# A change to a kernel

A Trainium2 kernel in raw Bass. Each change is traced through the code before it is run; then its result is given, and at the end why.

## The inputs

From the reference program:

~~~python
kernel_name = 'mk_adaln_attn_ffn_d1_seqx_r4_13d50c'
~~~

The reference program's inputs, by name, type and shape:

~~~text
x: float32 [2, 1024, 256]
cond_1024: float32 [2, 256]
mask_SxS_bk0: bool [1024, 1024]
L0_cond_score_w: float32 [256, 1]
L0_cond_score_b: float32 [1]
L0_attn_rms_w: float32 [256]
L0_attn_in_proj: float32 [256, 1024]
L0_attn_conv_w: float32 [512, 4]
L0_attn_conv_b: float32 [512]
L0_attn_x_proj: float32 [512, 48]
L0_attn_dt_w: float32 [16, 512]
L0_attn_dt_b: float32 [512]
L0_attn_A_log: float32 [512, 16]
L0_attn_D: float32 [512]
L0_attn_out_proj: float32 [512, 256]
L0_cond2_Wq: float32 [256, 256]
L0_cond2_Wk: float32 [256, 256]
L0_cond2_Wv: float32 [256, 256]
L0_cond2_Wt: float32 [256, 256]
L0_cond2_Wo: float32 [256, 256]
L0_ffn_w1_w: float32 [1024, 256]
L0_ffn_w1_s: float32 [1024]
L0_ffn_w2_w: float32 [1024, 256]
L0_ffn_w2_s: float32 [1024]
L0_ffn_h1_w: float32 [1024, 1024]
L0_ffn_h1_s: float32 [1024]
L0_ffn_h2_w: float32 [1024, 1024]
L0_ffn_h2_s: float32 [1024]
L0_ffn_w3_w: float32 [256, 1024]
L0_ffn_w3_s: float32 [256]
~~~

## The kernel

This version passes the check below. Parts that the changes do not touch are left out, as marked.

~~~python
import numpy as np
import concourse.bass as bass
from concourse import mybir
from concourse.alu_op_type import AluOpType as ALU
from contextlib import ExitStack
F32 = mybir.dt.float32
U8 = mybir.dt.uint8
I32 = mybir.dt.int32
ACT = mybir.ActivationFunctionType
AX = mybir.AxisListType
P = 128
B, S, DM = 2, 1024, 256
DI, NS, DR, KC = 512, 16, 16, 4
NH, HE = 16, 16
HID = 1024
KD = DM // P
CT = DI // P
T = 512
NT = T // P
HALVES = S // T
NCH = B * HALVES
NG = B * S // P
GB = S // P
KH = HID // P
QR = 32
# ... lines 26 to 32 stand in the diff
_at = 0
for _name, _n in (("rms_w", KD), ("conv_w", CT * KC), ("conv_b", CT), ("A_log", CT * NS), ("D", CT),
                  ("score_w", KD), ("cond", KD * B), ("score_b", 1), ("dt_one", 1), ("w1_s", KH), ("w2_s", KH), ("h1_s", KH),
                  ("h2_s", KH), ("w3_s", KD)):
    VEC[_name] = (_at, _at + _n)
    _at += _n
NVEC = _at
BROWS = 2
BSLOTS = 3
RING = 4
PIECES = NS // BROWS
PROLOGUE = {3: [("T", 0), ("T", 1)], 4: [("I", 0)], 5: [("I", 1)], 6: [("V", 0)], 8: [("V", 1)], 9: [("I", 2)], 10: [("I", 3)], 12: [("V", 2)],
            14: [("V", 3)], 16: [("X", 0)], 19: [("XT", 0), ("D", 0)], 20: [("D", 1)], 21: [("D", 2)], 22: [("D", 3)],
# ... lines 46 to 72 left out
def all_slots():
    head = [("T", 0, k) for k in range(KD)] + [("F", 0, 0)] + [("I", 0, m) for m in EARLY_I] + [("V", 0, m) for m in range(HEAD_CONV, CT)]
    head += [("X", 0, 0)] + [("D", 0, m) for m in range(CT)] + [("XT", 0, 0)]
    beside = [[] for _ in range(2 * NCH * NS)]
    for c in range(NCH):
        at = 2 * c * NS
# ... lines 79 to 83 left out
        else:
            for h, jobs in epilogue_slots(c - 1).items():
                beside[at + h] += jobs
        if c + 1 < NCH:
            for h, jobs in prologue_slots(c + 1).items():
                beside[at + h] += jobs
# ... lines 90 to 98 left out
    last = NCH - 1
# ... lines 100 to 106 left out
BATCH_STEPS = [f"{x}{i}" for i in range(GB // 2) for x in ("turn_x", "turn_x_out")]
# ... lines 108 to 121 left out
def turned(n, i):
    return NT * n + (LAST_TURNED if n == NCH * NS - 1 else TURNED).index(i) + 1
# ... lines 124 to 135 left out
        ("S", 1, 0): 3, ("MT", 1, 0): 2, ("W12", 0, 0): 3, ("WT", 0, 0): 3, ("H", 1, 0): 3, ("HT", 1, 0): 1,
        ("H", 2, 0): 3, ("HT", 2, 0): 1}
WARM_ZEROS = 8
WARM_HEAD = {"mag": 2, "V": 2, "X": 3}
def build(nc, x, w_in, w_out, w_x, w_dt, wq, wqT, wk, wvT, wtT, woT, w_outT, f1, f2, fh1, fh2, f3, mask, w1_s, w2_s, h1_s, h2_s, w3_s, vecs, consts, out):
    ctx = ExitStack()
    with ctx:
        def sb(name, shape, dt=F32):
            return ctx.enter_context(nc.sbuf_tensor(name, shape, dt))
        def sem(name):
            return ctx.enter_context(nc.semaphore(name))
        xt = sb("xt", [P, NG, DM])
        x1T = sb("x1T", [P, KD, S])
# ... lines 149 to 155 stand in the diff
        diag = sb("diag", [P, CT * KC * P])
        diagD = sb("diagD", [P, CT, P])
        xr = sb("xr", [P, CT * (T + KC - 1)])
        par = [sb(f"par{i}", [P, 4, CT * T]) for i in range(2)]
        scanmem = sb("scanmem", [P, BSLOTS * BROWS * T + RING * CT * T])
# ... lines 161 to 167 stand in the diff
        ss = sb("ss", [P, NG])
        cnt = sb("cnt", [P, NG])
        keep = sb("keep", [P, NG])
        keep1 = sb("keep1", [P, NG])
        scl = sb("scl", [P, NG])
        lnv = sb("lnv", [P, NG])
        fr = sb("fr", [P, 3, B])
        eps = sb("eps", [P, 1])
        half_b = sb("half_b", [P, CT])
        half_w = sb("half_w", [P, CT * KC])
        zero = sb("zero", [P, CT, KC - 1])
        tpD = sb("tpD", [P, KD, B, NH])
        u = sb("u", [P, KD, B * NH])
        a_sb = sb("a_sb", [P, GB, QR])
        wou = sb("wou", [P, CT, QR])
        g_sb = sb("g_sb", [P, KD, NH])
        qD = sb("qD", [P, KD, NH])
        r_sb = sb("r_sb", [P, KD, QR])
# ... lines 186 to 188 left out
        z_sb = sb("z_sb", [P, KD, QR])
# ... lines 190 to 197 left out
        ident = con[:, 0:P]
        bm = con[:, P:P + 2 * NH].rearrange("p (k h) -> p k h", k=KD)
        sel = con[:, P + 2 * NH:]
        sel_head, sel_w12, sel_h = sel[:, 0:NH], sel[:, P:P + 2 * NQ], sel[:, P + 2 * NQ:P + 2 * NQ + 2 * B]
        sel_batch = sel[:, P + 2 * NQ + 2 * B:]
        sel_same = sel[:, 0:P]
        a_x = wou[:, :, NH:QR]
        pT = a_sb
        def v(name):
            lo, hi = VEC[name]
            return vec[:, lo:hi]
        def xi(n):
            return par[n % 2][:, 0, :].rearrange("p (m t) -> p m t", m=CT)
# ... lines 211 to 216 left out
        def for_pool(n):
            room = xnT if n // NS == NCH - 1 else sm[:, :].rearrange("p (a t) -> p a t", t=T)
            return room[:, pool_sums(n) % 2, :]
        def scaling(n):
            return par[n % 2][:, 1, 0:NT * P].rearrange("p (i t) -> p i t", i=NT)
        win = wi[:, :].rearrange("p (k o) -> p k o", k=KD)
        Bb = scanmem[:, 0:BSLOTS * BROWS * T].rearrange("p (r t) -> p r t", t=T)
        hb = scanmem[:, BSLOTS * BROWS * T:].rearrange("p (r m t) -> p r m t", r=RING, m=CT)
# ... lines 225 to 253 left out
        last_slot = scanmem[:, BSLOTS * BROWS * T + (RING - 1) * CT * T:]
        scale_w12, scale_h1, scale_h2 = (last_slot[:, i * 512:(i + 1) * 512] for i in range(3))
        ff = last_slot[:, 3 * 512:3 * 512 + 2 * KH * QR].rearrange("p (a m q) -> p a m q", a=2, m=KH)
# ... lines 257 to 261 left out
        dA = ctx.enter_context(nc.psum_tensor("dA", [P, 2, T], F32))
        hT = ctx.enter_context(nc.psum_tensor("hT", [P, 2, DI], F32))
        yacc = ctx.enter_context(nc.psum_tensor("yacc", [P, 2, DI], F32))
        pp = ctx.enter_context(nc.psum_tensor("pp", [P, 2, 512], F32))
        brow = nc.dram_tensor("brow", [NCH, NS, T], F32, kind="Internal").ap()
        s_vec, s_w, s_aw, s_mrow, s_wout = sem("vec_in"), sem("w_in"), sem("aw_in"), sem("mrow_in"), sem("w_outT_in")
# ... lines 268 to 271 left out
        brow_out, out_done, gout_done = sem("brow_out"), sem("out_done"), sem("general_out_done")
# ... lines 273 to 326 left out
        def step(eng, b, name, i=None):
            if i is None:
                at = batch_base(b) + BATCH_STEPS.index(name)
                if at:
                    eng.wait_ge(chain, at)
# ... lines 332 to 337 left out
                ins.then_inc(self.s, 1)
                self.n += 1
                return self.n
            def after(self, n=None):
                self.eng.wait_ge(self.s, self.n if n is None else n)
        @block.sync
        def _(sp):
            def load_x(c):
                g = c * NT
                sp.dma_start(xt[:, g:g + NT, :], x[g * P:(g + NT) * P, :].rearrange("(g p) d -> p g d", p=P)).then_inc(s_x[c], 16)
            load_x(0)
            load_x(1)
            sp.dma_start(vec[:, :], vecs).then_inc(s_vec, 16)
            sp.dma_start(con[:, :], consts).then_inc(s_vec, 16)
            sp.dma_start(win, w_in.rearrange("(k p) o -> p k o", p=P)).then_inc(s_w, 16)
            sp.dma_start(wx[:, :, :], w_x.rearrange("(m p) o -> p m o", p=P)).then_inc(s_w, 16)
            sp.dma_start(wdt[:, :], w_dt).then_inc(s_w, 16)
            load_x(2)
            load_x(3)
            for i, w in enumerate((wq, wqT, wk, wvT, woT)):
                sp.dma_start(aw[:, i, :, :], w.rearrange("(k p) o -> p k o", p=P)).then_inc(s_aw, 16)
            sp.dma_start(wt, wtT.rearrange("(k p) o -> p k o", p=P)).then_inc(s_aw, 16)
            sp.dma_start(wo[:, :, :], w_out.rearrange("(m p) o -> p m o", p=P)).then_inc(s_aw, 16)
            for q in range(NQ):
# ... lines 362 to 369 stand in the diff
                        sp.wait_ge(bx_ready, 2 * BROWS * (piece - BSLOTS + 1))
                    if piece == PIECES + BSLOTS:
                        sp.wait_ge(ranked, 3)
                        sp.dma_start(woutT, w_outT.rearrange("(k p) o -> p k o", p=P)).then_inc(s_wout, 16)
                    slot = piece % BSLOTS
                    src = brow[n:n + 1, j * BROWS:(j + 1) * BROWS, :].to_broadcast([P, BROWS, T])
                    sp.dma_start(Bb[:, slot * BROWS:(slot + 1) * BROWS, :], src).then_inc(bb_in[slot], 16)
            wait_full(sp, ("Z", NCH - 1, 3))
            sp.dma_start(W1, f1.rearrange("(k p) o -> p k o", p=P)).then_inc(s_ff1, 16)
            sp.dma_start(W2, f2.rearrange("(k p) o -> p k o", p=P)).then_inc(s_ff2, 16)
            sp.dma_start(W3, f3.rearrange("(k p) o -> p k o", p=P)).then_inc(s_ff3, 16)
            wait_full(sp, ("O", NCH - 2, 1))
            sp.dma_start(w3_row, w3_s.to_broadcast([P, DM])).then_inc(s_ff3, 16)
            sp.dma_start(H1, fh1.rearrange("(k p) o -> p k o", p=P)).then_inc(s_ffh1, 16)
            sp.wait_ge(hT_ready, NCH * NS * NT)
            for rows_, w in ((scale_w12[0:2 * QR, :], w1_s), (scale_w12[2 * QR:, :], w2_s)):
                for half in range(2):
                    sp.dma_start(rows_[half * QR:(half + 1) * QR, :], w[:, half * 512:(half + 1) * 512].to_broadcast([QR, 512])).then_inc(s_scales, 16)
            for rows_, w in ((scale_h1, h1_s), (scale_h2, h2_s)):
                for half in range(2):
                    sp.dma_start(rows_[half * 2 * QR:(half + 1) * 2 * QR, :], w[:, half * 512:(half + 1) * 512].to_broadcast([2 * QR, 512])).then_inc(s_scales, 16)
# ... lines 391 to 395 left out
            for g, tiles, made, count_ in ((0, 2, out_ready, 1), (2, 2, out_ready, 2), (NT, NT, out_ready, 3), (3 * NT, NT, pool_out_ready, 1), (2 * NT, NT, out_ready, 4)):
# ... lines 397 to 411 left out
        def _(pe):
            mm = nc.tensor.matmul
            def job_F(job, o):
                pe.wait_ge(s_vec, 32)
                for b in range(B):
                    for k in range(KD):
                        c0 = VEC["cond"][0] + k * B + b
                        last = mm(o[:, b:b + 1], vec[:, c0:c0 + 1].to_broadcast([P, P]), v("score_w")[:, k:k + 1], start=k == 0, stop=k == KD - 1)
                return last
            def job_TP(job, o):
                pe.wait_ge(s_aw, 16 * 7)
                cond = v("cond").rearrange("p (k b) -> p k b", k=KD)
                for m in range(KD):
                    for k in range(KD):
                        last = mm(o[:, m * B:(m + 1) * B], wt[:, k, m * P:(m + 1) * P], cond[:, k, :], start=k == 0, stop=k == KD - 1)
                return last
            def job_U(job, o):
                wait_read(pe, ("TP", 0, 0))
                for k in range(KD):
                    for m in range(KD):
                        last = mm(o[:, k * B * NH:(k + 1) * B * NH], aw[:, 0, m, k * P:(k + 1) * P], tpD[:, m, :, :], start=m == 0, stop=m == KD - 1)
                return last
            def job_T(job, o):
                _, n, k = job
                if n == 0:
# ... lines 437 to 439 left out
                    for i in range(NT):
                        last = nc.tensor.transpose(o[:, i * P:(i + 1) * P], xt[:, i, k * P:(k + 1) * P], ident)
                    return last
                pe.wait_ge(scaling_ready, NT * n)
                for i in range(NT):
                    last = mm(o[:, i * P:(i + 1) * P], xt[:, n * NT + i, k * P:(k + 1) * P], scaling(n)[:, i, :], start=True, stop=True)
                return last
            def in_proj(n, o, col):
                wait_read(pe, ("T", n, 1))
                for k in range(KD):
                    last = mm(o, win[:, k, col:col + P], xnT[:, k, :], start=k == 0, stop=k == KD - 1)
                return last
            def job_I(job, o):
                _, n, m = job
                if n == 0 and m == EARLY_I[0]:
                    wait_read(pe, ("T", n, 0))
                    pe.wait_ge(s_w, 48)
                return in_proj(n, o, m * P)
            def job_Z(job, o):
# ... lines 459 to 461 left out
                return in_proj(n, o, DI + m * P)
            def job_V(job, o):
                _, n, m = job
                if n:
                    pe.wait_ge(tap_ready, CT * (n - 1) + m + 1)
                    for k in range(KC - 1):
                        last = mm(o, dg[:, m, k, :], xr3[:, m, k:k + T], start=False, stop=k == KC - 2, skip_group_check=True)
                    return last
                wait_read(pe, ("I", n, m))
                pe.wait_ge(halo_ready, n + 1)
                if m == HEAD_CONV:
                    pe.wait_ge(diag_ready, CT * KC + CT)
                for k in range(KC):
                    last = mm(o, dg[:, m, k, :], xr3[:, m, k:k + T], start=k == 0, stop=k == KC - 1)
                return last
            def job_X(job, o):
                _, n, _ = job
                for m in range(CT):
                    if m in ended_by_vector(n):
                        wait_read(pe, ("V", n, m))
                    elif n:
# ... lines 483 to 501 stand in the diff
                return mm(o[:, m * P:(m + 1) * P], src, ident, start=False, stop=last, is_transpose=True, skip_group_check=True)
            def job_Y(job, o):
                _, e, i = job
                n = NS * (e + 1) - 1
                pe.wait_ge(mac_done, vector_sums(n, i))
                if i == 3 and by_pool(n):
                    pe.wait_ge(pool_sum_done, pool_sums(n))
                if e < NCH - 1:
                    for m in range(CT):
                        skip(o, e, i, m, m == 0)
                for m in range(CT):
                    last = add_turned(o, m, yTd[:, e % 2, i // 2, m * P:(m + 1) * P], True)
                return last
            def job_O(job, o):
# ... lines 516 to 518 left out
                for i in range(1 if e == NCH - 1 else 2):
# ... lines 520 to 525 left out
                    for m in range(CT):
                        last = mm(o[:, i * DM:(i + 1) * DM], dx(e)[:, m, t0:t0 + P], wo[:, m, :], start=m == 0, stop=m == CT - 1)
                return last
            def job_OU(job, o):
                pe.wait_ge(s_wout, 16)
                for m in range(CT):
                    for k in range(KD):
                        last = mm(o[:, m * NH:(m + 1) * NH], woutT[:, k, m * P:(m + 1) * P], u[:, k, NH:2 * NH], start=k == 0, stop=k == KD - 1)
                return last
            def job_AP(job, o):
# ... lines 536 to 539 left out
                for m in range(CT):
                    last = mm(o[m * QR:(m + 1) * QR, :], wou[:, m, :], dx(e)[:, m, :], start=True, stop=True, tile_position=(0, m * QR))
                return last
            def job_AT(job, o):
                wait_read(pe, ("AP", 1, 0))
                for i in range(NT):
                    last = mm(o[:, i * NH:(i + 1) * NH], apart[:, i * P:(i + 1) * P], sel_head, start=True, stop=True)
# ... lines 547 to 559 left out
            def turn_rows(o, e, j):
                for k in range(KD):
                    for i in range(2):
                        g = e * NT + j + 2 * i
                        last = nc.tensor.transpose(o[:, (2 * k + i) * P:(2 * k + i + 1) * P], xt[:, g, k * P:(k + 1) * P], ident)
# ... lines 565 to 572 left out
            def rows_times_u(o, b, h):
                for i in range(NT):
                    for k in range(KD):
                        t0 = h * T + i * P
                        last = mm(o[:, i * NH:(i + 1) * NH], x1T[:, k, t0:t0 + P], u[:, k, b * NH:(b + 1) * NH], start=k == 0, stop=k == KD - 1)
                return last
            def heads_by_rows(o, w, first, tiles):
                for i in range(tiles):
                    q = i % NQ * QR
                    last = mm(o[q:q + QR, 0:DM], w[:, i, :], xt[:, first + i, :], start=i < NQ, stop=i + NQ >= tiles, tile_position=(0, q))
                return last
            def features_up(o, src):
                for k in range(KD):
                    last = mm(o[:, k * NH:(k + 1) * NH], src[:, k * P:(k + 1) * P], sel_head, start=True, stop=True)
                return last
            def rows_by_heads(b, o, w):
                for k in range(KD):
                    for i in range(GB):
                        last = mm(o[:, k * NH:(k + 1) * NH], xt[:, b * GB + i, k * P:(k + 1) * P], w[:, i, 0:NH], start=i == 0, stop=i == GB - 1)
                return last
            def weight_by_heads(o, w, src):
                for m in range(KD):
                    for k in range(KD):
                        last = mm(o[:, m * NH:(m + 1) * NH], aw[:, w, k, m * P:(m + 1) * P], src[:, k, :], start=k == 0, stop=k == KD - 1)
                return last
            def job_G(job, o):
                _, b, h = job
                if (b, h) == (1, 1):
                    wait_read(pe, ("AT", 1, 0))
                    for i in range(NT):
# ... lines 603 to 605 left out
                return heads_by_rows(o, a_sb[:, h * NT:(h + 1) * NT, :], b * GB + h * NT, NT)
# ... lines 607 to 615 left out
            def job_S(job, o):
# ... lines 617 to 620 left out
                for k in range(KD):
                    for q in range(NQ):
                        last = mm(o[q * QR:(q + 1) * QR, 0:QT], r_sb[:, k, :], x1T[:, k, q * QT:(q + 1) * QT], start=k == 0, stop=k == KD - 1, tile_position=(0, q * QR))
                return last
            def job_MT(job, o):
                wait_read(pe, ("S", job[1], 0))
                return nc.tensor.transpose(o[:, 0:P], st_neg.to_broadcast([P, P]), ident)
            def job_PT(job, o):
                pe.wait_ge(p_ready, job[1] + 1)
                for i in range(QT // P):
                    last = nc.tensor.transpose(o[:, i * P:(i + 1) * P], p_q[:, i * P:(i + 1) * P], ident)
                return last
            def job_LT(job, o):
                pe.wait_ge(share_ready, job[1] + 1)
                return mm(o[:, 0:1], sel_same, st_share, start=True, stop=True)
            def job_YV(job, o):
                wait_read(pe, ("PT", job[1], 0))
                for i in range(QT // P):
                    for q in range(NQ):
                        last = mm(o[q * QR:(q + 1) * QR, 0:DM], pT[:, i * NQ + q, :], xt[:, job[1] * GB + q * QT // P + i, :], start=i == 0, stop=i == QT // P - 1,
                                  tile_position=(0, q * QR))
# ... lines 642 to 648 left out
            def job_WO(job, o):
                wait_read(pe, ("VV", job[1], 0))
                for m in range(KD):
                    for k in range(KD):
                        last = mm(o[:, m:m + 1], aw[:, 4, k, m * P:(m + 1) * P], ov[:, k:k + 1], start=k == 0, stop=k == KD - 1)
                return last
            def turned_back(o, chosen, halves, whole):
                n = chosen.shape[1]
                pe.wait_ge(half_row, halves)
                for c in range(NQ):
                    if c == NQ // 2:
                        wait_read(pe, whole)
                    last = mm(o[:, c * n:(c + 1) * n], row[:, c * P:(c + 1) * P], chosen, start=True, stop=True)
                return last
            def job_W12(job, o):
# ... lines 664 to 667 left out
                for k in range(KD):
                    for j in range(NQ):
                        w, half = (W1, W2)[j // 2], j % 2
                        last = mm(o[j * QR:(j + 1) * QR, :], z_sb[:, k, :], w[:, k, half * 512:(half + 1) * 512], start=k == 0, stop=k == KD - 1,
                                  tile_position=(0, j * QR))
# ... lines 673 to 675 left out
            def job_FL(job, o):
                pe.wait_ge(flag_row, 1)
                return nc.tensor.transpose(o[0:1, 0:P], flag[:, 0:1], ident)
            def job_H(job, o):
# ... lines 680 to 683 left out
                for i in range(KH // 2):
                    for j in range(NQ):
                        half, k = j // 2, 2 * i + j % 2
                        last = mm(o[j * QR:(j + 1) * QR, :], ff[:, layer - 1, k, :], w[:, k, half * 512:(half + 1) * 512], start=i == 0, stop=i == KH // 2 - 1,
                                  tile_position=(0, j * QR))
# ... lines 689 to 691 left out
            def job_W3(job, o):
                wait_read(pe, ("HT", 2, 0))
                pe.wait_ge(s_ff3, 32)
                for i in range(KH // NQ):
                    for j in range(NQ):
                        k = NQ * i + j
                        last = mm(o[j * QR:(j + 1) * QR, 0:DM], ff[:, 0, k, :], W3[:, k, :], start=i == 0, stop=i == KH // NQ - 1, tile_position=(0, j * QR))
                return last
            def job_FB(job, o):
                wait_read(pe, ("W3", 0, 0))
                return mm(o[:, 0:DM], sel_batch[:, job[1]:job[1] + 1].to_broadcast([P, P]), row3, start=True, stop=True)
            jobs = dict(OU=job_OU, AP=job_AP, AT=job_AT, RX=job_RX, AX=job_AX, F=job_F, TP=job_TP, U=job_U, T=job_T, I=job_I, Z=job_Z, V=job_V, X=job_X, XT=job_XT, D=job_D, Y=job_Y,
                        O=job_O, R=job_R, A=job_A, G=job_G, GT=job_GT, M=job_M, RR=job_RR, S=job_S, MT=job_MT, PT=job_PT, LT=job_LT, YV=job_YV, YT=job_YT,
                        VV=job_VV, WO=job_WO, W12=job_W12, WT=job_WT, FL=job_FL, H=job_H, HT=job_HT, W3=job_W3, FB=job_FB)
            def keep_warm(products, dst=dA[:, 0, 0:P]):
                for _ in range(products):
                    mm(dst, ident, ident, start=True, stop=True)
            def wait_free(job):
                q = INDEX[job]
                name, n, m = job
                if n == 0 and name == "I":
                    if m < 2:
                        wait_read(pe, (("T", 0, 1), ("F", 0, 0))[m])
# ... lines 715 to 724 left out
            def transposes(n, i):
# ... lines 726 to 737 left out
                for m in range(CT):
                    last = nc.tensor.transpose(hT[:, i % 2, m * P:(m + 1) * P], hb[:, n % RING, m, i * P:(i + 1) * P], ident)
# ... lines 740 to 759 left out
            def last_transposes(i, ms):
# ... lines 761 to 765 left out
                for m in ms:
                    pe.wait_ge(scan_done, CT * n + m + 1)
                    last = nc.tensor.transpose(turned_bank(n, i)[:, m * P:(m + 1) * P], hb[:, n % RING, m, i * P:(i + 1) * P], ident)
                if ms[-1] == CT - 1:
                    last.then_inc(hT_ready, 1)
            def squares_turned(b, dst):
                for i in range(GB):
                    last = nc.tensor.transpose(dst[:, i // 4, (i % 4) * P:(i % 4 + 1) * P], ss[:, b * GB + i:b * GB + i + 1].to_broadcast([P, P]), ident)
                last.then_inc(mag_pe, 1)
            pe.wait_ge(pads_zero, 1)
            zeros = a_sb[:, :, :].rearrange("p i h -> p (i h)")
            for _ in range(WARM_ZEROS):
                mm(hT[:, 1, 0:GB * QR], zeros[:, 0:P], zeros, start=True, stop=True)
            for k in range(KD):
                run(("T", 0, k))
# ... lines 781 to 788 left out
            for i in range(NT):
                last = nc.tensor.transpose(hT[:, 0, i * P:(i + 1) * P], scl[:, i:i + 1].to_broadcast([P, P]), ident)
# ... lines 791 to 835 left out
            for job in TAIL:
                run(job)
                if job == ("FB", 0, 0):
                    mm(hT[:, 0, 0:DM], sel_batch[:, 1:2].to_broadcast([P, P]), row3, start=True, stop=True).then_inc(row_made, 1)
                keep_warm(WARM.get(job, 0))
            def general_batch(b):
                def did(ins):
                    ins.then_inc(chain, 1)
                for j in range(GB // 2):
                    step(pe, b, f"turn_x{j}")
                    for k in range(KD):
                        for i in range(2):
                            last = nc.tensor.transpose(pp[:, 0, (2 * k + i) * P:(2 * k + i + 1) * P], xt[:, b * GB + 2 * j + i, k * P:(k + 1) * P], ident)
                    did(last)
                step(pe, b, "a")
                for i in range(GB):
                    for k in range(KD):
                        last = mm(pp[:, 0, i * NH:(i + 1) * NH], x1T[:, k, i * P:(i + 1) * P], u[:, k, b * NH:(b + 1) * NH], start=k == 0, stop=k == KD - 1)
# ... lines 854 to 860 left out
                for j in range(2):
                    step(pe, b, f"s{j}")
                    for k in range(KD):
                        last = mm(pp[0:NH, 0, :], r_sb[:, k, 0:NH], x1T[:, k, j * 512:(j + 1) * 512], start=k == 0, stop=k == KD - 1)
                    did(last)
                for j in range(GB // 2):
                    step(pe, b, f"v{j}")
                    for i in range(2):
                        for k in range(KD):
                            t0 = (2 * j + i) * P
                            last = mm(pp[:, 0, i * DM:(i + 1) * DM], x1T[:, k, t0:t0 + P], aw[:, 3, k, :], start=k == 0, stop=k == KD - 1)
                    did(last)
                with pe.Fori(0, GB) as t:
                    for h in range(NH):
                        step(pe, b, f"row{h}", t)
                        for j in range(2):
                            last = mm(hT[:, j, :], ident[0:NH, h:h + 1].to_broadcast([NH, P]), sm[0:NH, j * 512:(j + 1) * 512], start=True, stop=True)
                        did(last)
                        step(pe, b, f"turn{h}", t)
                        for i in range(GB):
                            last = nc.tensor.transpose(yacc[:, i // 4, (i % 4) * P:(i % 4 + 1) * P], gsc[:, i * P:(i + 1) * P], ident)
                        did(last)
                        step(pe, b, f"pv{h}", t)
                        for i in range(GB):
                            last = mm(dA[:, 0, h * HE:(h + 1) * HE], gpT[:, i, :], gv[:, i, h * HE:(h + 1) * HE], start=i == 0, stop=i == GB - 1)
                        did(last)
                    step(pe, b, "turn_o", t)
                    for k in range(KD):
                        last = nc.tensor.transpose(pp[:, 0, k * P:(k + 1) * P], go[:, k * P:(k + 1) * P], ident)
                    did(last)
                    def layer(dst, w, src, outs_, ins_):
                        for m in range(outs_):
                            for k in range(ins_):
                                last = mm(dst(m), w[:, k, m * P:(m + 1) * P], src[:, k, :], start=k == 0, stop=k == ins_ - 1)
# ... lines 895 to 913 left out
                    for k in range(KD):
                        last = nc.tensor.transpose(pp[:, 1, k * P:(k + 1) * P], gf3[:, k, :], ident)
# ... lines 916 to 922 left out
        def _(act):
# ... lines 924 to 927 left out
            def ev_U(job, o):
                return A(u[:, :, :], o[:, 0:KD * B * NH].rearrange("p (k j) -> p k j", k=KD), ACT.Copy)
            def ev_T(job, o):
# ... lines 931 to 933 left out
                return A(xnT[:, k, :], o, ACT.Copy, scale=v("rms_w")[:, k:k + 1])
            def ev_I(job, o):
                _, n, m = job
                if m == 0:
                    if n:
                        act.wait_ge(conv_ready, HEAD_CONV)
                    if n % HALVES == 0:
                        wait_full(act, ("V", n - 1, 3))
                        A(xr3[:, :, 0:KC - 1], zero[:, :, :], ACT.Copy).then_inc(halo_ready, 1)
                    else:
# ... lines 944 to 946 left out
                        A(xr3[:, :, 0:KC - 1], xr3[:, :, T:T + KC - 1], ACT.Copy).then_inc(halo_ready, 1)
                    act.wait_ge(halo_ready, n + 1)
                if n == 0:
                    return A(xr3[:, m, KC - 1:], o, ACT.Copy)
                A(xr3[:, m, KC - 1:], o, ACT.Copy)
                A(o, o, ACT.Copy, scale=v("conv_w")[:, m * KC + KC - 1:m * KC + KC]).then_inc(tap_ready, 1)
                return None
            def ev_V(job, o):
                _, n, m = job
                if n >= 2:
                    wait_full(act, ("Y", n - 2, 3))
                    act.wait_ge(red_done, 2 * NS * (n - 1))
                if n == 0 and m == HEAD_CONV:
                    act.wait_ge(half_ready, 1)
                A(xi(n)[:, m, :], o, ACT.Identity, bias=half_b[:, m:m + 1], scale=0.5)
                if m not in ended_by_vector(n):
                    A(delta(n)[:, m, :], o, ACT.Tanh, bias=half_b[:, m:m + 1], scale=0.5).then_inc(freed(job), 1)
                    return None
                A(o, o, ACT.Tanh, bias=half_b[:, m:m + 1], scale=0.5).then_inc(product_tanh_ready, 1)
                return None
            def ev_X(job, o):
# ... lines 968 to 981 stand in the diff
            def ev_Z(job, o):
                _, n, m = job
                if n >= 2:
                    wait_read(act, ("Y", n - 2, 3))
                    wait_read(act, ("Y", n - 2, 1))
                    act.wait_ge(gated, 2 * (n - 1))
                A(gate(n)[:, m, :], o, ACT.Tanh, scale=0.5).then_inc(tanh_ready, 1)
                return None
            def ev_D(job, o):
                _, n, m = job
                A(delta(n)[:, m, :], o, ACT.Abs).then_inc(abs_ready, 1)
                return None
            def first_softplus(pair):
# ... lines 995 to 1005 left out
                A(d, d, ACT.Ln, bias=1.0).then_inc(head_sp_ready, 1)
            def softplus(n, m):
# ... lines 1008 to 1010 left out
                A(delta(n)[:, m, :], delta(n)[:, m, :], ACT.Ln, bias=1.0).then_inc(sp_ready, 1)
            def ev_R(job, o):
# ... lines 1013 to 1018 left out
                return A(dst, o.rearrange("p (k i t) -> p k i t", k=KD, i=2), ACT.Copy)
            def ev_OU(job, o):
                return A(wou[:, :, 0:NH], o[:, 0:CT * NH].rearrange("p (m h) -> p m h", m=CT), ACT.Copy, scale=0.5)
            def ev_AP(job, o):
                wait_read(act, ("PT", 0, 0))
                return A(apart, o, ACT.Copy)
            def ev_RX(job, o):
                return ev_R(("R", NCH - 1, job[2]), o)
            def ev_A(job, o):
# ... lines 1028 to 1030 left out
                return A(a_sb[:, h * NT:(h + 1) * NT, 0:NH], o[:, 0:NT * NH].rearrange("p (i h) -> p i h", i=NT), ACT.Copy)
            def ev_GT(job, o):
                return A(g_sb[:, :, :], o[:, 0:KD * NH].rearrange("p (k h) -> p k h", k=KD), ACT.Copy)
            def ev_RR(job, o, scale=-HE ** -0.5):
                return A(r_sb[:, :, 0:NH], o[:, 0:KD * NH].rearrange("p (k h) -> p k h", k=KD), ACT.Copy, scale=scale)
            def softmax(b):
                wait_read(act, ("S", b, 0))
                A(p_q, p_q, ACT.Exp, bias=st_neg, scale=-1.0, accum_out=st_sum).then_inc(p_ready, 1)
            def quarter_weight(b):
                wait_read(act, ("MT", b, 0))
                own.mark(A(st_w, st_neg, ACT.Exp, bias=st_top, scale=-1.0))
                act.wait_ge(p_ready, b + 1)
                own.after()
                A(st_share, st_sum, ACT.Copy, scale=st_w).then_inc(share_ready, 1)
            def ev_PT(job, o):
                quarter_weight(job[1])
                return A(pT[:, :, :], o[:, 0:GB * QR].rearrange("p (i h) -> p i h", i=GB), ACT.Copy)
            def ev_YV(job, o):
                wait_read(act, ("LT", job[1], 0))
                A(st_c, st_recip, ACT.Copy, scale=st_w).then_inc(c_ready, 1)
                act.wait_ge(c_ready, job[1] + 1)
                return A(y_row, o[:, 0:DM], ACT.Copy, scale=st_c)
            def ev_YT(job, o):
                return A(yv[:, :, :], o[:, 0:KD * NH].rearrange("p (k h) -> p k h", k=KD), ACT.Copy)
            def ev_WO(job, o):
                return A(z_sb[:, :, job[1]], o[:, 0:KD], ACT.Copy)
            def ev_HT(job, o):
                dst = ff[:, job[1] % 2, :, 0:B].rearrange("p (h c) b -> p c h b", h=2)
                return A(dst, o[:, 0:KH * B].rearrange("p (c h b) -> p c h b", c=NQ, h=2), ACT.Gelu)
            evs = dict(OU=ev_OU, AP=ev_AP, RX=ev_RX, HT=ev_HT, U=ev_U, T=ev_T, I=ev_I, V=ev_V, X=ev_X, XT=ev_XT, Z=ev_Z, D=ev_D, R=ev_R, A=ev_A, GT=ev_GT, RR=ev_RR,
# ... lines 1061 to 1079 left out
            def square(g):
                if g % NT == 0 or (g < GB and g % NT == 1):
                    act.wait_ge(s_x[g // NT], 16)
# ... lines 1083 to 1088 left out
            A(xr3[:, :, 0:KC - 1], zero[:, :, :], ACT.Copy).then_inc(halo_ready, 1)
            for k in range(KD):
                read(("T", 0, k))
            def rstd(b):
# ... lines 1093 to 1096 left out
                gs = slice(b * GB, (b + 1) * GB)
                own.mark(A(lnv[:, gs], ss[:, gs], ACT.Ln, bias=eps[:, :], scale=1.0 / DM))
# ... lines 1099 to 1106 left out
            A(scl_0, hT[:, 0, :], ACT.Copy).then_inc(scl_row, 1)
# ... lines 1108 to 1119 left out
            for i in range(2):
                A(magrow[:, i * 512:(i + 1) * 512], hT[:, i, :], ACT.Copy).then_inc(mag_act, 1)
# ... lines 1122 to 1134 left out
            def mul_step(n, i):
# ... lines 1136 to 1140 left out
                A(hc[:, e % 2, :], turned_bank(n, i), ACT.Copy, scale=CTs[:, c % 2, i, s:s + 1]).then_inc(mul_done, 1)
            def pool_mul_step(n):
                c, s = n // NS, n % NS
                if by_pool(n):
# ... lines 1145 to 1147 left out
                    A(for_pool(n), hT[:, 1, :], ACT.Copy, scale=CTs[:, c % 2, 3, s:s + 1]).then_inc(pool_mul_done, 1)
            def first_sum(n, i):
# ... lines 1150 to 1153 left out
                A(yTd[:, c % 2, i // 2, :], hT[:, 1, :], ACT.Copy, scale=CTs[:, c % 2, i, 0:1]).then_inc(first_sum_done, 1)
            def carry_step(n):
                c, s = n // NS, n % NS
                if c % HALVES == 0:
                    act.wait_ge(scan_done, CT * (n + 1))
                    A(carry[:, s, :], hb[:, n % RING, :, T - 1], ACT.Copy).then_inc(carry_done, 1)
# ... lines 1160 to 1185 left out
            for job in BESIDE[-1] + TAIL:
# ... lines 1187 to 1189 left out
                if job[0] == "WT":
                    wait_full(act, job)
                    src = bank(job)[:, 0:2 * KH * B].rearrange("p (c j b) -> p c j b", c=NQ, j=NQ)
                    A(ff_silu.rearrange("p (h c) b -> p c h b", h=2), src[:, :, 0:2, :], ACT.Silu).then_inc(silu_ready, 1)
                    act.preload_act_table(ACT.Gelu)
            act.wait_ge(row_made, 1)
            A(fb_row, hT[:, 0, 0:DM], ACT.Copy).then_inc(row_copied, 1)
            def general_batch(b):
                def did(ins):
                    ins.then_inc(chain, 1)
                for j in range(GB // 2):
                    step(act, b, f"turn_x_out{j}")
                    did(A(x1T[:, :, 2 * j * P:2 * (j + 1) * P], pp[:, 0, :].rearrange("p (k t) -> p k t", k=KD), ACT.Copy))
                step(act, b, "a_out")
                did(A(a_sb[:, :, 0:NH], pp[:, 0, 0:GB * NH].rearrange("p (i h) -> p i h", i=GB), ACT.Copy))
# ... lines 1205 to 1208 left out
                for j in range(2):
                    step(act, b, f"s{j}_out")
                    did(A(sm[0:NH, j * 512:(j + 1) * 512], pp[0:NH, 0, :], ACT.Copy))
                for j in range(GB // 2):
                    step(act, b, f"v_out{j}")
                    did(A(gv[:, 2 * j:2 * j + 2, :], pp[:, 0, :].rearrange("p (i o) -> p i o", i=2), ACT.Copy))
                with act.Fori(0, GB) as t:
                    for h in range(NH):
                        step(act, b, f"exp{h}", t)
                        did(A(gsc, gsc, ACT.Exp, bias=gst[:, 1:2], accum_out=gst[:, 2:3]))
                        step(act, b, f"turn_out{h}", t)
                        did(A(gpT, yacc[:, :, :].rearrange("p a (i t) -> p (a i) t", i=4), ACT.Copy))
                    step(act, b, "turn_o_out", t)
                    did(A(goT, pp[:, 0, 0:DM].rearrange("p (k t) -> p k t", k=KD), ACT.Copy))
                    step(act, b, "wo_out", t)
                    did(A(gz, pp[:, 0, 0:DM].rearrange("p (k t) -> p k t", k=KD), ACT.Copy))
# ... lines 1225 to 1235 left out
        def _(pool):
# ... lines 1237 to 1245 left out
            for m in range(CT):
                for k in range(KC):
                    nc.gpsimd.tensor_scalar(dg[:, m, k, :], ident, v("conv_w")[:, m * KC + k:m * KC + k + 1], 1.0, ALU.mult, ALU.mult).then_inc(diag_ready, 1)
            for m in range(CT):
                nc.gpsimd.tensor_scalar(diagD[:, m, :], ident, v("D")[:, m:m + 1], 1.0, ALU.mult, ALU.mult).then_inc(diag_ready, 1)
# ... lines 1251 to 1257 left out
            def input_step(n, pair):
# ... lines 1259 to 1265 left out
                if n >= RING:
                    pool.wait_ge(hT_ready, NT * (n - RING + 1))
# ... lines 1268 to 1270 left out
                ms = slice(2 * pair, 2 * pair + 2)
                nc.gpsimd.tensor_tensor(hb[:, n % RING, ms, :], dx(c)[:, ms, :], Bb[:, row:row + 1, :].to_broadcast([P, 2, T]), ALU.mult).then_inc(bx_ready, 1)
# ... lines 1273 to 1279 left out
            def conv_end(n, m):
                acc, t = xi(n)[:, m, :], delta(n)[:, m, :]
# ... lines 1282 to 1285 left out
            def row_scaling(n):
# ... lines 1287 to 1289 left out
                for i in range(NT):
                    g = n * NT + i
                    nc.gpsimd.tensor_scalar(scaling(n)[:, i, :], ident, scl[:, g:g + 1], 1.0, ALU.mult, ALU.mult).then_inc(scaling_ready, 1)
            def step_times_input(n, ms):
                for m in ms:
# ... lines 1295 to 1297 left out
                    nc.gpsimd.tensor_tensor(dx(n)[:, m, :], delta(n)[:, m, :], xi(n)[:, m, :], ALU.mult).then_inc(dx_ready, 1)
            def kept_rows():
                pool.wait_ge(s_mrow, 16 * NQ)
# ... lines 1301 to 1303 left out
                gs = slice(GB, 2 * GB)
# ... lines 1305 to 1326 left out
            pool.wait_ge(hT_ready, NCH * NS * NT)
            nc.gpsimd.memset(ff, 0.0).then_inc(ff_zero, 1)
            pool.wait_ge(row_copied, 1)
            g = 3 * NT
            nc.gpsimd.tensor_tensor(outs[:, 1, NT:2 * NT, :], xt[:, g:g + NT, :], fb_row[:, None, :].to_broadcast([P, NT, DM]), ALU.add).then_inc(pool_out_ready, 1)
        @block.vector
        def _(dve):
            V = nc.vector
            own = Own(dve, dve_own)
            def conv_taps(n, m, taps):
                acc = xi(n)[:, m, :]
                for k in taps:
                    if k == 0:
# ... lines 1340 to 1344 left out
                        tap = V.tensor_scalar(acc, xr3[:, m, 0:T], half_w[:, m * KC:m * KC + 1], half_b[:, m:m + 1], ALU.mult, ALU.add)
                    else:
                        own.after()
                        tap = V.scalar_tensor_tensor(acc, xr3[:, m, k:k + T], half_w[:, m * KC + k:m * KC + k + 1], acc, ALU.mult, ALU.add)
# ... lines 1349 to 1352 left out
            def conv_finish(n, m):
                dve.wait_ge(conv_tanh_ready, m + 1)
                V.scalar_tensor_tensor(xi(n)[:, m, :], delta(n)[:, m, :], 1.0, xi(n)[:, m, :], ALU.add, ALU.mult).then_inc(xi_ready, 1)
# ... lines 1356 to 1360 left out
            def gate_tile(e, i, o):
                for m in (CT - 2, CT - 1):
                    wait_read(dve, ("Z", e, m))
                t0 = slice(i * P, (i + 1) * P)
# ... lines 1365 to 1372 left out
            def ev_V(job, o):
# ... lines 1374 to 1377 left out
                return V.scalar_tensor_tensor(xi(n)[:, m, :], o, 1.0, xi(n)[:, m, :], ALU.add, ALU.mult)
# ... lines 1379 to 1382 left out
            def ev_D(job, o):
# ... lines 1384 to 1389 left out
                if n == 0 and m % 2:
                    wait_read(dve, ("D", 0, m - 1))
                    wait_read(dve, job)
                    ms = slice(m - 1, m + 1)
                    V.tensor_tensor(dx(0)[:, ms, :], delta(0)[:, ms, :], xi(0)[:, ms, :], ALU.mult).then_inc(dx_ready, 2)
# ... lines 1395 to 1397 left out
            def ev_O(job, o):
                _, e, j = job
                for i in range(1 if e == NCH - 1 else 2):
                    g = e * NT + j + 2 * i
                    last = V.scalar_tensor_tensor(xt[:, g, :], xt[:, g, :], keep1[:, g:g + 1], o[:, i * DM:(i + 1) * DM], ALU.mult, ALU.add)
                return last
            def ev_AX(job, o):
                rows_keep = keep1[:, 3 * NT:4 * NT]
                return V.tensor_tensor(a_x[:, :, :], o[:, 0:NT * NH].rearrange("p (i h) -> p i h", i=NT), rows_keep[:, :, None].to_broadcast([P, NT, NH]), ALU.mult)
            def ev_AT(job, o):
                wait_read(dve, ("AX", 1, 0))
                return V.tensor_tensor(a_sb[:, NT:2 * NT, 0:NH], o[:, 0:NT * NH].rearrange("p (i h) -> p i h", i=NT), a_x[:, :, :], ALU.add)
# ... lines 1410 to 1445 left out
            def ev_WT(job, o):
                dve.wait_ge(silu_ready, 1)
                dve.wait_ge(ff_zero, 1)
                src = o[:, 0:2 * KH * B].rearrange("p (c j b) -> p c j b", c=NQ, j=NQ)
                gate_, dst = ff_silu.rearrange("p (h c) b -> p c h b", h=2), ff[:, 0, :, 0:B].rearrange("p (h c) b -> p c h b", h=2)
                return V.tensor_tensor(dst, gate_, src[:, :, 2:4, :], ALU.mult)
            def ev_W3(job, o):
                return V.tensor_tensor(row3, o[:, 0:DM], w3_row, ALU.mult)
            def ev_FB(job, o):
                b = job[1]
                for at, tiles in ((0, 2), (2, 2), (NT, NT)) if b == 0 else ((0, NT),):
                    g = b * GB + at
                    V.tensor_tensor(outs[:, b, at:at + tiles, :], xt[:, g:g + tiles, :], o[:, None, 0:DM].to_broadcast([P, tiles, DM]), ALU.add).then_inc(out_ready, 1)
# ... lines 1459 to 1480 left out
            for i, g in enumerate(range(0, GB, 2)):
                if g % NT == 0:
                    dve.wait_ge(s_x[g // NT], 16)
# ... lines 1484 to 1496 left out
            for g in range(NT):
# ... lines 1498 to 1510 left out
            kept(slice(0, NT), 0)
# ... lines 1512 to 1521 left out
            for g in range(NT, GB):
# ... lines 1523 to 1525 left out
            kept(slice(NT, GB), 0)
# ... lines 1527 to 1554 left out
            def mac_step(n, i):
# ... lines 1556 to 1560 left out
                src, cs = turned_bank(n, i), CTs[:, c % 2, i, s:s + 1]
                wait_sum(dve, n - 1, i)
                V.scalar_tensor_tensor(dst, src, cs, dst, ALU.mult, ALU.add).then_inc(mac_done, 1)
# ... lines 1564 to 1589 left out
            def general_batch(b):
# ... lines 1591 to 1594 left out
                with dve.Fori(0, GB) as t:
# ... lines 1596 to 1611 left out
                    def by_row(dst, src, name, n):
                        return V.tensor_tensor(dst, src, v(name)[:, :, None].to_broadcast([P, n, P]), ALU.mult)
# ... lines 1614 to 1631 left out
            V.tensor_copy(flag[0:1, 0:1], flag_i[:, :]).then_inc(flag_ready, 1)
            with dve.If(dve.value_load(flag_i[0:1, 0:1], min_val=0, max_val=1)):
                for b in range(B):
                    general_batch(b)
def layout(i):
    def parts(name, a):
        a = np.asarray(a)
        n = a.shape[0] // P
        return a.reshape((n, P) + a.shape[1:]).swapaxes(0, 1).reshape(P, -1)
    cols = {
        "rms_w": i["L0_attn_rms_w"], "conv_w": i["L0_attn_conv_w"], "conv_b": i["L0_attn_conv_b"],
        "A_log": i["L0_attn_A_log"], "D": i["L0_attn_D"], "score_w": i["L0_cond_score_w"],
        "cond": np.asarray(i["cond_1024"]).T, "w1_s": i["L0_ffn_w1_s"], "w2_s": i["L0_ffn_w2_s"],
# ... lines 1645 to 1659 stand in the diff
        x_proj, dt_rows, np.asarray(i["L0_cond2_Wq"]),
        np.asarray(i["L0_cond2_Wq"]).T, np.asarray(i["L0_cond2_Wk"]), np.asarray(i["L0_cond2_Wv"]).T,
        np.asarray(i["L0_cond2_Wt"]).T, np.asarray(i["L0_cond2_Wo"]).T, np.asarray(i["L0_attn_out_proj"]).T, np.asarray(i["L0_ffn_w1_w"]).T,
        np.asarray(i["L0_ffn_w2_w"]).T, np.asarray(i["L0_ffn_h1_w"]).T, np.asarray(i["L0_ffn_h2_w"]).T,
        np.asarray(i["L0_ffn_w3_w"]).T, np.asarray(i["mask_SxS_bk0"]), *(np.asarray(i[f"L0_ffn_{n}_s"]).reshape(1, -1) for n in ("w1", "w2", "h1", "h2", "w3")), np.concatenate(packed, axis=1),
        np.concatenate([eye, parts("heads", heads), *sel], axis=1),
    ]
def kernel(**inputs):
    import concourse.bacc as bacc
    from concourse.bass_utils import run_bass_kernel_spmd
    nc = bacc.Bacc("TRN2", target_bir_lowering=False, num_devices=1)
    arrays, args = {}, []
    for n, a in enumerate(layout(inputs)):
        a = np.ascontiguousarray(a)
# ... lines 1674 to 1678 left out
    return r.results[0]["out_0"].reshape(B, S, DM)
~~~

## The check

Each version is built for the chip and then run in the instruction-level simulator with its race detector on. The run must end, and the outputs must be finite and agree with the reference within bounds. A version can fail by a data race, a semaphore race, a deadlock, NaN or inf, wrong values, a read of memory that it has not written, or a refusal by the build. The simulator fills memory that was never written with NaN and refuses most reads of bytes that still belong to an earlier tile.

## Change 1, to the kernel above

~~~diff
--- before.py
+++ after.py
@@ -26,7 +26,8 @@
 NQ = P // QR
 NSEL = P + 2 * NQ + 2 * B + B
 QT = S // NQ
-XW = DR + 1 + 2 * NS
+XW = 2 * QR
+TH = T // 2
 FLT_MAX = float(np.finfo(np.float32).max)
 EPS = 1e-5
 VEC = {}
@@ -149,7 +150,7 @@
         wi = sb("wi", [P, KD * 2 * DI])
         wo = sb("wo", [P, CT, DM])
         wx = sb("wx", [P, CT, XW])
-        wdt = sb("wdt", [DR + 1, DI])
+        wdt = sb("wdt", [QR + DR + 1, 2 * DI])
         aw = sb("aw", [P, 5, KD, DM])
         vec = sb("vec", [P, NVEC])
         con = sb("con", [P, P + 2 * NH + NSEL])
@@ -161,7 +162,7 @@
         hc = sb("hc", [P, 2, T])
         xnT = sb("xnT", [P, KD, T])
         yTd = sb("yTd", [P, 2, 2, DI])
-        dbc = sb("dbc", [XW, T])
+        dbc = sb("dbc", [P, TH])
         CTs = sb("CTs", [P, 2, NT, NS])
         carry = sb("carry", [P, NS, CT])
         Aneg = sb("Aneg", [P, CT * NS])
@@ -362,8 +363,9 @@
                 sp.dma_start(mrow[q * QR:(q + 1) * QR, :], mask[0:1, q * QT:(q + 1) * QT].to_broadcast([QR, QT])).then_inc(s_mrow, 16)
             for n in range(NCH):
                 wait_read(sp, ("X", n, 0))
-                sp.dma_start(brow[n], dbc[DR + 1:DR + 1 + NS, :]).then_inc(brow_out, 16)
-                sp.wait_ge(brow_out, 16 * (n + 1))
+                for i in range(2):
+                    sp.dma_start(brow[n][:, i * TH:(i + 1) * TH], dbc[(2 + i) * QR:(2 + i) * QR + NS, :]).then_inc(brow_out, 16)
+                sp.wait_ge(brow_out, 32 * (n + 1))
                 for j in range(PIECES):
                     piece = PIECES * n + j
                     if piece >= BSLOTS:
@@ -483,19 +485,24 @@
                         pe.wait_ge(pool_xi_ready, len(POOL_ENDS) * (n - 1) + m + 1)
                     else:
                         pe.wait_ge(xi_ready, m + 1)
-                    last = mm(o[0:XW, :], wx[:, m, :], xi(n)[:, m, :], start=m == 0, stop=m == CT - 1)
+                    for q in range(NQ):
+                        part, half = q // 2, q % 2
+                        last = mm(o[q * QR:(q + 1) * QR, 0:TH], wx[:, m, part * QR:(part + 1) * QR], xi(n)[:, m, half * TH:(half + 1) * TH], start=m == 0, stop=m == CT - 1,
+                                  tile_position=(0, q * QR))
                 return last
             def job_XT(job, o):
                 _, n, _ = job
                 wait_read(pe, ("X", n, 0))
-                w = XW
-                for i in range(NT):
-                    last = nc.tensor.transpose(o[:, i * w:(i + 1) * w], dbc[:, i * P:(i + 1) * P], ident[0:w, 0:w])
+                for i in range(TH // P):
+                    last = nc.tensor.transpose(o[:, i * P:(i + 1) * P], dbc[:, i * P:(i + 1) * P], ident)
                 return last
             def job_D(job, o):
                 _, n, m = job
                 wait_read(pe, ("X", n, 0))
-                return mm(o, wdt[:, m * P:(m + 1) * P], dbc[0:DR + 1, :], start=True, stop=True)
+                for i in range(2):
+                    at = i * DI + m * P
+                    last = mm(o[:, i * TH:(i + 1) * TH], wdt[:, at:at + P], dbc[0:QR + DR + 1, :], start=True, stop=True)
+                return last
             def skip(o, e, i, m, first):
                 mm(o[:, m * P:(m + 1) * P], diagD[:, m, :], xi(e)[:, m, i * P:(i + 1) * P], start=first, stop=False, skip_group_check=True)
             def add_turned(o, m, src, last):
@@ -968,14 +975,14 @@
                 _, n, _ = job
                 if n:
                     wait_full(act, ("D", n - 1, 3))
-                    act.wait_ge(brow_out, 16 * n)
-                return A(dbc[:, :], o[0:XW, :], ACT.Identity, bias=v("dt_one")[0:XW, :])
+                    act.wait_ge(brow_out, 32 * n)
+                return A(dbc[:, :], o[:, 0:TH], ACT.Identity, bias=v("dt_one"))
             def ev_XT(job, o):
                 _, n, _ = job
                 if n >= 2:
                     act.wait_ge(mac_done, vector_sums(NS * (n - 1) - 1, 3))
-                w = XW
-                return A(CTs[:, n % 2, :, :], o[:, 0:NT * w].rearrange("p (i w) -> p i w", i=NT)[:, :, DR + 1 + NS:w], ACT.Copy)
+                src = o[:, 0:TH].rearrange("p (j q w) -> p q j w", j=TH // P, q=NQ)[:, 2:NQ, :, NS:2 * NS]
+                return A(CTs[:, n % 2, :, :].rearrange("p (q j) s -> p q j s", q=2), src, ACT.Copy)
             def conv_tanh(n, m):
                 act.wait_ge(conv_ready, m + 1)
                 A(delta(n)[:, m, :], xi(n)[:, m, :], ACT.Tanh).then_inc(conv_tanh_ready, 1)
@@ -1645,15 +1652,17 @@
         "h1_s": i["L0_ffn_h1_s"], "h2_s": i["L0_ffn_h2_s"], "w3_s": i["L0_ffn_w3_s"],
     }
     packed = [np.broadcast_to(np.asarray(i["L0_cond_score_b"]).reshape(1, 1), (P, 1)) if n == "score_b" else
-              (np.arange(P) == DR).astype(np.float32).reshape(P, 1) if n == "dt_one" else parts(n, cols[n]) for n in VEC]
+              (np.isin(np.arange(P), (DR, QR + DR))).astype(np.float32).reshape(P, 1) if n == "dt_one" else parts(n, cols[n]) for n in VEC]
     eye = np.eye(P, dtype=np.float32)
     quad, at = np.arange(P)[:, None] // QR, np.arange(P)[:, None] % QR
     def chosen(n, which):
         return (np.arange(n)[None, :] == which).astype(np.float32)
     sel = [np.tile(chosen(QR, at), (1, NQ)), chosen(2 * NQ, np.where(at < B, 2 * quad + at, -1)), chosen(2 * B, np.where(at < B, quad // 2 * B + at, -1)), chosen(B, at)]
     x_proj = np.asarray(i["L0_attn_x_proj"])
-    x_proj = np.concatenate([x_proj[:, :DR], np.zeros((DI, 1), np.float32), x_proj[:, DR:]], axis=1)
+    x_proj = np.concatenate([x_proj[:, :DR], np.zeros((DI, QR - DR), np.float32), x_proj[:, DR:]], axis=1)
     dt_rows = np.concatenate([np.asarray(i["L0_attn_dt_w"]), np.asarray(i["L0_attn_dt_b"]).reshape(1, -1)], axis=0)
+    gap = np.zeros((QR, DI), np.float32)
+    dt_rows = np.concatenate([np.concatenate([dt_rows, gap]), np.concatenate([gap, dt_rows])], axis=1)
     heads = (np.arange(DM)[:, None] // HE == np.arange(NH)[None, :]).astype(np.float32)
     return [
         np.asarray(i["x"]).reshape(B * S, DM), np.asarray(i["L0_attn_in_proj"]), np.asarray(i["L0_attn_out_proj"]),
~~~

### Trace

**1.** The hunks in order.
- Constants: `XW` goes from 49 to 64, and `TH = 256` is new.
- SBUF: `wdt` goes from [17, 512] to [49, 1024]. `dbc` goes from [49, 512] to [128, 256]. `wx` grows through `XW`.
- SP: two stores into `brow[n]`, with `brow_out` waited at 32*(n+1).
- PE `job_X`: four column tiles per m. `job_XT`: two 128x128 transposes. `job_D`: two matmuls into column halves of one bank.
- ACT `ev_X`: all 128 partitions, and the `brow_out` wait becomes 32*n. `ev_XT`: a new 4-D view into `CTs`.
- Host: the `dt_one` mask, the padded `x_proj`, the block-shaped `dt_rows`.

**2.** Host layout of `wx`. `x_proj[:, :DR]` has 16 columns, the zeros add QR - DR = 16, and the rest is 2*NS = 32, so the total is 64 = `XW`. Columns 0..15 are dt, 16..31 zero, 32..47 B, 48..63 C. The load `wx[:, :, :]` from `(m p) o` has matching shapes. Three DMAs still feed `s_w`, so `pe.wait_ge(s_w, 48)` still counts all of them.

**3.** `job_X` at m = 0, with `part, half = q // 2, q % 2`:
- q=0: partitions 0..31, weight columns 0..31, tokens 0..255.
- q=1: partitions 32..63, same weights, tokens 256..511.
- q=2: partitions 64..95, weight columns 32..63, tokens 0..255.
- q=3: partitions 96..127, weight columns 32..63, tokens 256..511.

Do four open groups in one bank clear one another's bits? The Trainium skill's PSUM page says a `first_mm` clears the bank only on the quadrants that the matmul writes, and that groups in different quadrants are independent. Each group owns exactly one quadrant, so m = 1..3 accumulate onto their own sums. All four use row position 0 with K = 128, so these are column tiles of one row tile, which may share a bank. `tile_position=(0, q*QR)` matches each output's start partition.

**4.** Is `last` enough as the completion signal? It is q=3 of m=3. The tensor engine page states that matmuls complete in program order, so the other three quadrants have landed by then.

**5.** `ev_X` writes `dbc[:, :]` from `o[:, 0:TH]`, [128, 256] on both sides. The bias `v("dt_one")` is [128, 1], with ones at partitions 16 and 48. Those rows come from zero weight columns, so they become exactly 1. Rows 17..31 and 49..63 become 0. Every byte of `dbc` is written, so no NaN remains for the wider reads.

**6.** `job_D`, weights first. `dt_rows` is 17x512, and with the 32-row gap below or above it becomes 49x512. Two blocks side by side make 49x1024, the shape of `wdt`.
- i=0 reads columns m*128 on: rows 0..16 carry weights and bias, rows 17..48 are zero. It uses dbc rows 0..15 and the one in row 16, giving tokens 0..255.
- i=1 reads columns 512 + m*128: rows 32..48 carry the same content. It uses dbc rows 32..47 and the one in row 48, giving tokens 256..511.

For m=3, i=1, `at` = 896 and ends at 1024, in bounds. The zero rows multiply finite data only. The output halves are 0:256 and 256:512.

**7.** Does the second `start=True` in that bank spoil the first half? It clears bits and not data. The first matmul had `stop=True`, and nothing accumulates onto columns 0..255 afterwards. The later reader takes finished values.

**8.** `brow`: i=0 stores rows 64..79 (B, tokens 0..255) to columns 0..255, and i=1 stores rows 96..111 (B, tokens 256..511) to 256..511. Both are [16, 256]. For n=0 SP waits for 32, for n=1 for 64, for n=3 for 128. Could a partial count pass? All increments available by trip n total exactly 32*(n+1), so both stores must be complete before the broadcasts read `brow`.

**9.** Reuse of `dbc`: `ev_X` for n=1 waits `brow_out` at 32. The n=1 stores cannot contribute, since they follow `wait_read(sp, ("X", n, 0))`. The wait on ("D", n-1, 3) is retained and follows the second matmul. XT(n-1) also reads `dbc`; its place in the PE job order is in slot tables that the diff does not alter, and the PE completes in order ahead of X(n).

**10.** `job_XT` transposes dbc columns 0..127 and 128..255, so bank column j*128 + r holds dbc row r for token j*128 + partition of each half. `ev_XT` views this as (j=2, q=4, w=32), takes q = 2, 3 and w = 16..31. Row 64+16 = 80 is the first C row of half 0, and 112 that of half 1. The destination tile is (q j): q=1, j=0 is tile 2, tokens 256..383. That is the right order. Both sides are [128, 2, 2, 16], a partition dimension and three free ones.

**11.** Space: growth is 240 (`wx`) + 2048 (`wdt`) - 1024 (`dbc`) = 1264 bytes per partition. The printed large allocations are 16384+8192+8192+4096+1024+4096+10240+528+1208+8192+2048+8240+65536+45056+4096+4096+8192+1024+512+256+256 = 201464. The small printed ones add 384 + 24+4+16+64+48+256+256+1024+512+128+128+256+256 = 3356, giving 204820. About 208 KiB is about 212,800, leaving about 8,000 for the omitted allocations. `sm` may take 4096 and a mask row 1024 of that. The total cannot be formed; this remains a modest risk.

**12.** Unprinted aliases of `dbc` or further waits on `brow_out` cannot be judged. In the printed code every use of both is converted, and `XW` is left only in the shape of `wx`.

**13.** Weighing: layout, accumulation and counts all agree. The riskiest new access is the four-quadrant accumulation in `job_X`, closed by `o[q * QR:(q + 1) * QR, 0:TH]` giving each group its own quadrant. The remaining doubt is SBUF space, which would be a build refusal. The forecast is that the version passes.

Verdict before the run: it passes the check (chance of passing: 85 in 100).

### Result

The version passed the check.

## Why change 1 passed

A near version failed with a semaphore race:

~~~text
SemaphoreRace: PE (I-318) waits for semaphore $101 w_in >= 48, which can be met by SP (I-56) (incremented it to 16), SP (I-57) (incremented it to 32), SP (I-58) (incremented it to 48) and also by SP (I-57) (incremented it to 32), SP (I-58) (incremented it to 48), SP (I-59) (incremented it to 64): on hardware the wait may pass after either.
~~~

From that version to this one:

~~~diff
--- before.py
+++ after.py
@@ -151,5 +151,5 @@
         wo = sb("wo", [P, CT, DM])
         wx = sb("wx", [P, CT, XW])
-        wdt = sb("wdt", [QR + DR + 1, DI])
+        wdt = sb("wdt", [QR + DR + 1, 2 * DI])
         aw = sb("aw", [P, 5, KD, DM])
         vec = sb("vec", [P, NVEC])
@@ -353,6 +353,5 @@
             sp.dma_start(win, w_in.rearrange("(k p) o -> p k o", p=P)).then_inc(s_w, 16)
             sp.dma_start(wx[:, :, :], w_x.rearrange("(m p) o -> p m o", p=P)).then_inc(s_w, 16)
-            for i in range(2):
-                sp.dma_start(wdt[i * QR:i * QR + DR + 1, :], w_dt).then_inc(s_w, 16)
+            sp.dma_start(wdt[:, :], w_dt).then_inc(s_w, 16)
             load_x(2)
             load_x(3)
@@ -502,6 +501,6 @@
                 wait_read(pe, ("X", n, 0))
                 for i in range(2):
-                    rows = slice(i * QR, i * QR + DR + 1)
-                    last = mm(o[:, i * TH:(i + 1) * TH], wdt[rows, m * P:(m + 1) * P], dbc[rows, :], start=True, stop=True, tile_position=(i * QR, 0))
+                    at = i * DI + m * P
+                    last = mm(o[:, i * TH:(i + 1) * TH], wdt[:, at:at + P], dbc[0:QR + DR + 1, :], start=True, stop=True)
                 return last
             def skip(o, e, i, m, first):
@@ -1663,4 +1662,6 @@
     x_proj = np.concatenate([x_proj[:, :DR], np.zeros((DI, QR - DR), np.float32), x_proj[:, DR:]], axis=1)
     dt_rows = np.concatenate([np.asarray(i["L0_attn_dt_w"]), np.asarray(i["L0_attn_dt_b"]).reshape(1, -1)], axis=0)
+    gap = np.zeros((QR, DI), np.float32)
+    dt_rows = np.concatenate([np.concatenate([dt_rows, gap]), np.concatenate([gap, dt_rows])], axis=1)
     heads = (np.arange(DM)[:, None] // HE == np.arange(NH)[None, :]).astype(np.float32)
     return [
~~~

Three loads add 16 each to `s_w`: `win`, `wx`, and `sp.dma_start(wdt[:, :], w_dt).then_inc(s_w, 16)`. They can bring it to 48 at most. The PE wait in `job_I`, `pe.wait_ge(s_w, 48)`, therefore passes only when all three have landed, whatever their completion order.

This was an easy place to break, because the change needs the dt weights and bias twice in `wdt`, once per half of the tokens. The near version loaded it with `for i in range(2):`, one DMA per row block. That made four increments and a total of 64, while its wait stayed at 48.

The message names this: PE (I-318) waits for `w_in >= 48`, which SP (I-56), (I-57), (I-58) can meet, and also SP (I-57), (I-58), (I-59). Any three of the four loads give 48, so the one still missing may be `win`, which `in_proj` reads next.

The deciding rule is in the message: a wait must not be reachable with the help of an increment that it did not count and that is ordered neither after the wait nor after the increments it counted. The Trainium skill's DMA page supports it for the chip: DMAs in flight that share a semaphore can fill a count early, and the issuing queue does not order their completion. The single load puts the total back at the value waited for, as in the earlier passing kernel, which also had one `wdt` load. No chip run is given.

The trace in hindsight. The forecast was right. Step 2 decided it: "Three DMAs still feed `s_w`" matches three increments of 16 against a wait of 48, and the near version's failure turns on exactly that count. Step 13 nevertheless names the four-quadrant accumulation in `job_X` as riskiest.

The growth of 240 + 2048 - 1024 = 1264 bytes and the printed sum of 204820 recount correctly.

Step 9 rested on job tables printed only in part and on the unprinted body of `wait_read`; step 11's 4096 bytes for `sm` was a guess; step 12 left aliases open. The pass settles the space doubt for the build, and the checker found no unordered reuse of `dbc`.

To carry over. When a change alters how a shared weight buffer is loaded, count every DMA that increments the shared semaphore. The total must equal the value its wait names, unless each further load is ordered after the wait or after the loads it counts; one load more without such an order lets a different set of loads satisfy the same wait.
